# A change to a kernel

A Trainium2 kernel in raw Bass for eight cores. Each change is traced through the code before it is run; then its result is given, and at the end why.

## The inputs

From the reference program:

~~~python
kernel_name = 'mk_decoder_preln_d2_seqx_r8_15be74'
~~~

The reference program's inputs, by name, type and shape, before any split over the cores:

~~~text
x: float32 [4, 256, 256]
ctx_1024: float32 [4, 256, 128]
L0_attn_w_q: float32 [256, 256]
L0_attn_w_k: float32 [256, 256]
L0_attn_w_v: float32 [256, 256]
L0_attn_w_o: float32 [256, 256]
L0_xattn_in_proj_w: float32 [256, 128]
L0_xattn_conv_w: float32 [256, 1, 4]
L0_xattn_conv_b: float32 [256]
L0_xattn_x_proj_w: float32 [40, 256]
L0_xattn_dt_proj_w: float32 [256, 8]
L0_xattn_dt_proj_b: float32 [256]
L0_xattn_A_log: float32 [256, 16]
L0_xattn_D: float32 [256]
L0_ffn_c_fc: float32 [256, 1024]
L0_ffn_c_proj: float32 [256, 1024]
L1_attn_key: float32 [2, 256, 256]
L1_attn_value: float32 [2, 256, 256]
L1_attn_Wqkv: float32 [768, 256]
L1_attn_Wproj: float32 [256, 256]
L1_attn_bproj: float32 [256]
L1_xattn_Wq: float32 [256, 2048]
L1_xattn_Wk: float32 [128, 2048]
L1_xattn_Wv: float32 [128, 2048]
L1_xattn_Wo: float32 [2048, 256]
L1_xattn_gq: float32 [128]
L1_xattn_gk: float32 [128]
L1_ffn_wg: float32 [32, 256]
L1_ffn_w1: float32 [32, 256, 96]
L1_ffn_v1: float32 [32, 256, 96]
L1_ffn_w2: float32 [32, 96, 256]
~~~

## The kernel

This version passes the check below. Parts that the changes do not touch are left out, as marked.

~~~python
from contextlib import ExitStack
import concourse.bass as bass
from concourse import mybir
F32 = mybir.dt.float32
BF16 = mybir.dt.bfloat16
I32 = mybir.dt.int32
F32R = mybir.dt.float32r
ALU = mybir.AluOpType
ACT = mybir.ActivationFunctionType
AX = mybir.AxisListType
P = 128
B, S, D = 4, 256, 256
T = B * S // P
KD = D // P
TOK = B * S
CD = 128
H, HD = 16, 16
NS, DR, TAPS = 16, 8, 4
CSEG = S + TAPS - 1
F = 1024
KF = F // P
NCORES = 8
OH = H // B
# ... lines 24 to 26 left out
XW = XH * XD
# ... lines 28 to 31 left out
GT = GW // P
EPS = 1e-5
SBANKS = (0, 1)
DECAY_BANKS = (3, 6)
PAIRS = P // (2 * HD)
WO_BANKS = (4, 5, 0, 1)
GATED_BANKS = (0, 1, 4, 5)
CONTEXT_BANKS = ((6, 7), (2, 3))
# ... lines 40 to 45 stand in the diff
ROOT_FACTOR = ROOT_PART ** 5 * 3 / 8
NEG = -1e30
CPC = TAPS + 3 + NS
CREDIT = 4
class Own:
    def __init__(self, eng, sem):
        self.eng, self.sem, self.n = eng, sem, 0
    def __call__(self, ins):
# ... lines 54 to 56 left out
def decoder(nc, a, out, b_scratch):
    with ExitStack() as ctx:
# ... lines 59 to 62 left out
        bank = [ctx.enter_context(nc.psum_tensor(f"bank{i}", [P, 512], F32)) for i in range(8)]
# ... lines 64 to 76 left out
        mv = sb("mv", [P, T, 2])
        nv = sb("nv", [P, T])
        ny = sb("ny", [P, T])
        nt = sb("nt", [P, T])
# ... lines 81 to 83 left out
        QK = sb("QK", [P, 2, KD, TOK])
        QT, KT = QK[:, 0], QK[:, 1]
        ATTN = sb("ATTN", [P, 4224])
        V = ATTN[:, 0:2176].rearrange("p (t h d) -> p t h d", t=T, h=H)
# ... lines 88 to 91 left out
        rden = sb("rden", [P, 2, H])
# ... lines 93 to 102 left out
        CTXP = sb("CTXP", [P, B * CSEG])
        CTX = CTXP.rearrange("p (b l) -> p b l", b=B)
        CF = sb("CF", [P, KD, F])
        CPT = sb("CPT", [P, KF, D], BF16)
# ... lines 107 to 125 left out
        QS = CPT[:].rearrange("p k n -> p (k n)").bitcast(F32)[:, 0:B * P].rearrange("p (b q) -> p b q", b=B)
        ATO = sb("ATO", [P, B * OH, HD])
# ... lines 128 to 130 left out
        rdo = sb("rdo", [P, B * OH])
        VV = ATTN[:, 0:2 * XW].rearrange("p (t n) -> p t n", t=2)
        WKV = QK[:].rearrange("p a k n -> p (a k n)").rearrange("p (w n) -> p w n", w=2)
        KTC = QK[:].rearrange("p a k n -> p (a k n)").rearrange("p (h s) -> p h s", h=XH)
# ... lines 135 to 137 left out
        QO = X[:].rearrange("p t e -> p (t e)").rearrange("p (h b q) -> p h b q", h=OH, b=B)
# ... lines 139 to 156 left out
        CP = shared("CP", [P, KF, D])
# ... lines 158 to 163 left out
        inw = shared("inw", [P, KD, CD])
# ... lines 165 to 179 left out
        CFR = shared("CFR", [P, KD, F], F32R)
# ... lines 181 to 193 left out
        W2 = [w.rearrange("p (i e) -> p i e", e=D) for w in (W2A[:], CF[:].rearrange("p k n -> p (k n)"), KRAW[1])]
        together = (("inw", "pch_xpw"), ("own", "dtw"), ("wa", "wp", "bp", "gqk_wg"), ("we5", "we6"), ("w2_1", "w2_2"))
        group = {n: g for g in together for n in g}
        first = {n: group.get(n, (n,))[0] for n in a}
        whole = {n: 16 * len(group.get(n, (n,))) for n in a}
        load_sems = {n: sem(f"load_{n}") for n in a if first[n] == n}
        load = {n: load_sems[first[n]] for n in a}
# ... lines 201 to 204 left out
        def ev(name):
            if name not in names:
                names[name] = sem(name)
            return names[name]
# ... lines 209 to 213 left out
        def _(sp):
            def get(name, dst):
                sp.dma_start(dst, a[name]).then_inc(load[name], 16)
            get("inw", inw[:])
            get("pch_xpw", pch_xpw[:])
            get("x", X[:])
            get("ctxT", CTX[:, :, TAPS - 1:])
            get("w0", W0.rearrange("p k n -> p (k n)").rearrange("p (j k o) -> p j k o", j=4, k=KD))
            get("own", own_[:])
            get("dtw", dtw[3 * 2 * NS:, :])
            get("cf", CF[:])
            get("cp", CP[:])
            get("wa", WA[:])
            get("wp", WP[:])
            get("bp", bp[:])
            get("gqk_wg", gqk_wg[:])
            sp.wait_ge(ev("xd"), 2)
            sp.dma_start(b_scratch, XR[0:NS, :]).then_inc(ev("b_saved"), 16)
            sp.wait_ge(ev("b_saved"), 16)
            for n in range(NS):
                if n == 1:
                    sp.wait_ge(ev("dt_sum"), KD)
                if n >= len(BROWS):
# ... lines 237 to 244 stand in the diff
            get("wo", WO)
            sp.wait_ge(ev("pj_mm"), T)
            get("we4", WE[4])
            sp.wait_ge(ev("xn_t"), 8)
            get("we5", WE[5])
            get("we6", WE[6])
            sp.wait_ge(ev("kv_mm3"), 2)
            sp.wait_ge(ev("q_mm3"), 2)
            for g in range(4):
                get("we%d" % g, WE[g])
            get("w2_0", W2[0])
            sp.wait_ge(ev("s_mm3"), 8)
            get("we7", WE[7])
            sp.wait_ge(ev("kt_mm"), XH // 2)
            get("w2_1", W2[1])
            get("w2_2", W2[2])
            for name in load:
                sp.wait_ge(load[name], whole[name])
            sp.wait_ge(ev("x_final"), 1)
            sp.dma_start(out, XO[:]).then_inc(ev("stored"), 16)
            sp.wait_ge(ev("stored"), 16)
        @block.gpsimd
        def _(pool):
            own = Own(pool, own_p)
            pool.sem_inc(ev("y_acc"), CREDIT)
# ... lines 270 to 286 left out
            pool.wait_ge(load["inw"], whole["inw"])
            pool.wait_ge(load["pch_xpw"], whole["pch_xpw"])
# ... lines 289 to 294 left out
            def root(n, y, v):
                pool.wait_ge(ev("var"), n)
                pool.tensor_tensor(y, v, mhalf[:, 0:v.shape[-1]], ALU.pow).then_inc(ev("root"), 1)
            own(pool.memset(BC[:], 0.0))
            own(pool.tensor_tensor(comb[:], identf[:, 0:2 * NS], identf[:, 2 * NS:4 * NS], ALU.add))
            own(pool.tensor_tensor(comb[:], comb[:], identf[:, 4 * NS:6 * NS], ALU.add))
# ... lines 301 to 304 left out
            for j in range(4):
                pool.tensor_scalar(T2f[:, j * KD * D:(j + 1) * KD * D], W0f[:, j * KD * D:(j + 1) * KD * D],
                                   sw[:, j:j + 1], MAGIC, ALU.mult, ALU.add).then_inc(ev("w0_scaled"), 1)
# ... lines 308 to 313 left out
            for j in range(4):
                pool.tensor_scalar(W0T[:, j].rearrange("p k o -> p (k o)"), T2f[:, j * KD * D:(j + 1) * KD * D], -MAGIC,
                                   1.0, ALU.add, ALU.mult).then_inc(ev("w0t"), 1)
            pool.wait_ge(load["own"], whole["own"])
            for c in range(2):
                cs = slice(c * 512, c * 512 + 512)
# ... lines 320 to 328 left out
            def scan_inputs(m):
                n, half = m // 2, slice(m % 2 * 512, m % 2 * 512 + 512)
                pool.wait_ge(ev("b_row%d" % (n % len(BROWS))), 16 * (n // len(BROWS) + 1))
                if m >= 2:
                    pool.wait_ge(ev("scan"), CREDIT + 2 * (m - 2) + KD)
                pool.tensor_tensor(DBU[m % 2], DTU[:, :, half],
                                   BROWS[n % len(BROWS)][:, half].unsqueeze(1).broadcast_to([P, KD, 512]), ALU.mult
                                   ).then_inc(ev("dbu"), 1)
            def sum_states(m):
                pool.wait_ge(ev("cm"), CREDIT + m + 1)
                pool.wait_ge(ev("y_acc"), CREDIT + m)
                ys = Y[:, :, m % 2 * 512:m % 2 * 512 + 512]
                pool.tensor_tensor(ys, ys, PROD[:, m % 2].rearrange("p (k b) l -> p k (b l)", k=KD), ALU.add
                                   ).then_inc(ev("y_acc"), 1)
            pool.wait_ge(ev("dt_sum"), KD)
            half = slice(TOK // 2, TOK)
            pool.tensor_tensor(DTU[:, 0, half], DT[:, 0, half], U[:, 0, half], ALU.mult).then_inc(ev("dt_ready"), 1)
            pool.wait_ge(ev("dt_ready"), 2)
            scan_inputs(0)
            scan_inputs(1)
            for k in range(KD):
                own(pool.tensor_scalar(Y[:, k, :], U[:, k, :], pch[:, k, TAPS + 1:TAPS + 2], 1.0, ALU.mult, ALU.mult))
            for m in range(2 * NS):
                if m + 2 < 2 * NS:
# ... lines 353 to 362 stand in the diff
                if i >= 2:
                    pool.wait_ge(ev("qz_t"), i - 1)
                pool.tensor_scalar(QZ[:, i % 2, :], SQ[:, i % 2, :], -MAGIC, 1.0, ALU.add, ALU.mult
                                   ).then_inc(ev("qz"), 1)
                pool.wait_ge(ev("norm_root"), 1)
                t, q = i // 4, i % 4
                keys = KRAW[t][:, q * 512:q * 512 + 512].rearrange("p (h d) -> p h d", h=4)
                norms = rk[:, t * XH + 4 * q:t * XH + 4 * q + 4].unsqueeze(2).broadcast_to([P, 4, XD])
                pool.tensor_tensor(keys, keys, norms, ALU.mult).then_inc(ev("kn"), 1)
                if i == 5:
                    pool.wait_ge(ev("w_hi"), 1)
                    pool.tensor_tensor(WA2[1][:], WA[:], WA2[0][:].bitcast(F32), ALU.subtract).then_inc(ev("w_lo"), 1)
            root(5, ny[:, lo], nv[:, lo])
            root(6, ny[:, hi], nv[:, hi])
            root(7, ny[:, 0:1], nv[:, 0:1])
            root(8, ny[:, 0:1], nv[:, 0:1])
        @block.scalar
# ... lines 380 to 385 stand in the diff
            act.wait_ge(load["w0"], whole["w0"])
            for j in range(4):
                act.activation(U.rearrange("p k n -> p (k n)")[:, j * KD * D:(j + 1) * KD * D],
                               W0f[:, j * KD * D:(j + 1) * KD * D],
                               ACT.Abs, accum_out=absW[:, j:j + 1]).then_inc(ev("abs_w"), 1)
            act.wait_ge(ev("abs_w"), 4)
            act.wait_ge(load["cf"], whole["cf"])
            act.activation(U.rearrange("p k n -> p (k n)"), CF[:].rearrange("p k n -> p (k n)"), ACT.Abs,
                           accum_out=absW[:, 4:5]).then_inc(ev("abs_w"), 1)
            act.wait_ge(ev("abs_w"), 5)
            act.wait_ge(load["cp"], whole["cp"])
            act.activation(U.rearrange("p k n -> p (k n)"), CP[:].rearrange("p k n -> p (k n)"), ACT.Abs,
                           accum_out=absW[:, 5:6]).then_inc(ev("abs_w"), 1)
            act.wait_ge(ev("abs_w"), 6)
            for c in range(2):
                for k in range(KD):
                    act.wait_ge(ev("conv_mm"), 2 * c + k + 1)
                    act.activation(U[:, k, c * 512:c * 512 + 512], bank[4 + 2 * c + k][:], ACT.Silu,
                                   bias=pch[:, k, TAPS:TAPS + 1]).then_inc(ev("u"), 1)
            def x_rows(c):
                act.wait_ge(ev("xp_mm"), c + 1)
                act.activation(XR[:, c * 512:c * 512 + 512], bank[4 + 2 * c][0:3 * 2 * NS + DR, :], ACT.Copy
# ... lines 408 to 416 left out
            act.wait_ge(ev("xq_t"), 1)
            act.activation(XQT[:, 0, :], bank[0][:].bitcast(BF16), ACT.Copy).then_inc(ev("xqt"), 1)
            x_rows(1)
            magnitudes(0)
            for c in range(2):
                act.wait_ge(ev("sbc_mm"), c + 1)
                act.activation(SBC[:, c * 512:c * 512 + 512], bank[2 + c][:], ACT.Copy).then_inc(ev("sbc"), 1)
# ... lines 424 to 429 stand in the diff
                act.wait_ge(ev("qk_mm0"), 4 + i + 1)
# ... lines 431 to 438 stand in the diff
                    t = 2 * i + j
                    ins = act.activation(V[:, t, :, 0:HD], bank[2 + i][:, j * D:(j + 1) * D].rearrange(
                        "p (h d) -> p h d", h=H), ACT.Copy, scale=co[:, t:t + 1])
                ins.then_inc(ev("v_out0"), 1)
            def exponentials(b, u):
                g, nk = H * b + u, 1 + u % 2
                act.wait_ge(ev("mx0"), g + 1)
                act.wait_ge(ev("t_mm0"), CREDIT + g - 1)
                sbank = bank[SBANKS[u % len(SBANKS)]]
                for j in range(2):
                    ins = act.activation(PR[:, u % 2, j, 0:nk * P], sbank[:, j * S:j * S + nk * P], ACT.Exp,
                                         bias=mx[:, u % 4, j:j + 1])
                ins.then_inc(ev("exp0"), 1)
            def probs_out(b, u):
                g, nk = H * b + u, 1 + u % 2
                act.wait_ge(ev("t_mm0"), CREDIT + g + 1)
                act.wait_ge(ev("o_mm0"), CREDIT + g - 1)
                act.activation(PT[:, u % 2, :, 0:nk, :], bank[2][:].rearrange(
                    "p (j k q) -> p j k q", j=2, k=2)[:, :, 0:nk, :], ACT.Copy).then_inc(ev("pt0"), 1)
            def decay(m):
                half = slice(m % 2 * 512, m % 2 * 512 + 512)
                for k in range(KD):
                    act.wait_ge(ev("scan"), CREDIT + 2 * m + k - 1)
                    act.activation(DECAY[k][:].rearrange("p (b l) -> p b l", b=2)[:, :, 1:],
                                   DT[:, k, half].rearrange("p (b l) -> p b l", b=2)[:, :, 1:],
                                   ACT.Exp, scale=A2[:, k, m // 2:m // 2 + 1]).then_inc(ev("da"), 1)
            for i in range(4):
                values_out(i)
            act.wait_ge(ev("v_out0"), 4)
            act.wait_ge(ev("dt_relu"), 4)
            for k in range(KD):
                act.activation(DECAY[k][:].rearrange("p (b l) -> p b l", b=2)[:, :, 0], onesf[:, 0:2], ACT.Copy,
                               scale=0.0)
            def key_rows(n):
                b, hp = n // (H // 2), n % (H // 2)
                if n % (H // 2 * 2) == 0:
                    act.wait_ge(ev("k_out"), 2 + b)
                if n >= PAIRS:
                    act.wait_ge(ev("s_mm0"), CREDIT + 2 * (n - PAIRS) + 2)
                act.activation(KM[:, hp % PAIRS, :], KT[:, hp // PAIRS, b * S:(b + 1) * S], ACT.Copy,
# ... lines 479 to 484 left out
            for g in range(H * B):
                exponentials(g // H, g % H)
                if g >= 1:
                    probs_out((g - 1) // H, (g - 1) % H)
                if g % 2 == 0 and g // 2 + 2 < H // 2 * B:
                    key_rows(g // 2 + 2)
                if g % 2 == 0 and g:
# ... lines 492 to 500 stand in the diff
                for j in range(4):
                    h = 4 * q + j
                    ins = act.activation(sqj[:, j % 2, j // 2 * XD:(j // 2 + 1) * XD], KRAW[t][:, h * XD:(h + 1) * XD],
# ... lines 504 to 521 stand in the diff
                act.wait_ge(ev("ln1"), half + 1)
# ... lines 523 to 532 stand in the diff
                    act.wait_ge(ev("xn_t"), 4 * (L - 2) + n + 1)
                    act.activation(XN2[0][:, n % 2, n // 2 * 512:n // 2 * 512 + 512], bank[XN_BANKS[L][n]][:], ACT.Copy
                                   ).then_inc(ev("xn_hi"), 1)
            act.wait_ge(ev("gated"), B)
            for u in range(4, 7):
                context(u)
            high(2, 0)
            context(7)
            for i in range(T + 2):
                if i == 3:
                    act.wait_ge(load["wa"], whole["wa"])
                    act.activation(WA2[0][:], WA[:], ACT.Copy).then_inc(ev("w_hi"), 1)
# ... lines 545 to 552 left out
                    act.wait_ge(ev("relu"), i + 1)
                    act.activation(SQ[:, i % 2, :], RL[:, i % 2, :], ACT.Square).then_inc(ev("square"), 1)
                    if i == 0:
                        high(2, 1)
                if i >= 2:
                    t = i - 2
                    act.wait_ge(ev("qz_t"), t + 1)
                    if t >= 2:
# ... lines 561 to 566 stand in the diff
                act.activation(KTC[:, 2 * p:2 * p + 2, :].rearrange("p h s -> p (h s)"), bank[KT_BANKS[p]][:], ACT.Copy,
                               scale=g2[:]).then_inc(ev("kt_out"), 1)
            high(3, 0)
            for p in range(XH // 4):
                cross_keys_out(p)
            high(3, 1)
            for c in range(2):
                act.wait_ge(ev("kv_mm3"), c + 1)
                act.activation(KV3[:, c * 512:c * 512 + 512], bank[4 + c][:], ACT.Copy).then_inc(ev("kv_out3"), 1)
            def own_exp(u):
# ... lines 577 to 579 left out
                for j in range(2):
                    ins = act.activation(PR[:, u % 2, j, :], bank[1 + u % 3][:, j * S:(j + 1) * S], ACT.Exp,
                                         bias=mx[:, u % 4, j:j + 1])
                ins.then_inc(ev("exp3"), 1)
            def own_probs_out(u):
# ... lines 585 to 587 left out
                act.activation(PT[:, u % 2], bank[6 + u % 2][:].rearrange("p (j k q) -> p j k q", j=2, k=2), ACT.Copy
# ... lines 589 to 597 left out
            for c in range(4):
                act.wait_ge(ev("cq_mm"), c + 1)
                act.activation(QTC[:, 4 * c:4 * c + 4, :].rearrange("p h q -> p (h q)"), bank[4 + c][:], ACT.Copy
# ... lines 601 to 604 left out
            def cross_exp(p):
# ... lines 606 to 608 left out
                for j in range(2):
                    h = 2 * p + j
                    ins = act.activation(PR[:, p % 2, j, :], bank[(2, 3, 0)[p % 3]][:, j * S:(j + 1) * S], ACT.Exp,
                                         bias=nb[:, p % 4, j:j + 1], scale=rs[:, h:h + 1], accum_out=den[:, h:h + 1])
                ins.then_inc(ev("cross_exp"), 1)
            def cross_probs_out(p):
# ... lines 615 to 617 left out
                act.activation(PT[:, p % 2], bank[4 + p % 2][:].rearrange("p (j k q) -> p j k q", j=2, k=2), ACT.Copy
                               ).then_inc(ev("cross_pt"), 1)
            def cross_heads_out(p):
# ... lines 621 to 623 left out
                act.activation(OT[:, p % 2].rearrange("p j q -> p (j q)"), bank[6 + p % 2][:, 0:2 * P], ACT.Copy
                               ).then_inc(ev("cross_ot"), 1)
            for p in range(XH // 2 + 2):
                if p < XH // 2:
                    cross_exp(p)
                if 1 <= p <= XH // 2:
                    cross_probs_out(p - 1)
                if p >= 2:
# ... lines 632 to 637 stand in the diff
                    act.wait_ge(ev("moe_h"), g - 1)
                act.activation(SG[:, g % 2, :], bank[2 + 2 * (g % 2)][:, 0:GW], ACT.Silu).then_inc(ev("moe_sg"), 1)
            def hidden_out(g):
                act.wait_ge(ev("moe_t_mm"), g + 1)
                if g >= 2:
                    act.wait_ge(ev("moe_y_mm"), g - 1)
                act.activation(HT3[:, g % 2, :], bank[6 + g % 2][:, 0:GW], ACT.Copy).then_inc(ev("moe_ht"), 1)
            for g in range(NG + 1):
# ... lines 646 to 650 left out
        def _(dve):
            own = Own(dve, own_v)
            def inverse_root(src, mul, add, out_scale, v, y, t, i):
                c = (ROOT_FACTOR * out_scale) ** -2
                own(dve.tensor_scalar(v, src, mul * c, add * c, ALU.mult, ALU.add))
                own(dve.tensor_scalar(i, v.bitcast(I32), 1, None, ALU.arith_shift_right))
                own(dve.tensor_scalar(y.bitcast(I32), i, -1.0, float(ROOT_BITS), ALU.mult, ALU.add))
                own(dve.tensor_tensor(t, y, y, ALU.mult))
                own(dve.scalar_tensor_tensor(t, t, -1.0, v, ALU.mult, ALU.mult))
                own(dve.scalar_tensor_tensor(y, t, ROOT_STEP1, y, ALU.add, ALU.mult))
                own(dve.tensor_tensor(t, y, y, ALU.mult))
                own(dve.scalar_tensor_tensor(t, t, -1.0, v, ALU.mult, ALU.mult))
                own(dve.scalar_tensor_tensor(t, t, ROOT_STEP2[0], t, ALU.add, ALU.mult))
                return dve.scalar_tensor_tensor(y, t, ROOT_STEP2[1], y, ALU.add, ALU.mult)
            def sums(tiles):
                for t in tiles:
                    ins = dve.bn_stats(stats[:, t, :], X[:, t, :])
                own(ins)
                for t in tiles:
                    ins = dve.bn_aggr(mv[:, t, :], stats[:, t, :])
                own(ins)
            def variance(n, v, src):
                dve.tensor_scalar(v, src, EPS, None, ALU.add).then_inc(ev("var"), 1)
                dve.wait_ge(ev("root"), n)
            def deviations(n, tiles):
                ts = slice(tiles[0], tiles[-1] + 1)
                variance(n, nv[:, ts], mv[:, ts, 1])
            def normalise(event, tiles):
                for t in tiles:
                    dve.tensor_scalar(XN[:, t, :], X[:, t, :], mv[:, t, 0:1], ny[:, t:t + 1], ALU.subtract, ALU.mult
                                      ).then_inc(ev(event), 1)
            halves = (range(T // 2), range(T // 2, T))
            def quantise(src):
                own(dve.tensor_reduce(am[:], src[:], AX.X, ALU.max, apply_absolute_value=True))
                own(dve.tensor_scalar(am[:], am[:], EPS, None, ALU.max))
# ... lines 686 to 688 left out
                for t in range(T):
                    ins = dve.tensor_scalar(src[:, t, :], src[:, t, :], sx[:, t:t + 1], MAGIC, ALU.mult, ALU.add)
# ... lines 691 to 697 left out
            for name in ("cm", "scan", "on0"):
                dve.sem_inc(ev(name), CREDIT)
            dve.wait_ge(load["x"], whole["x"])
            sums(range(T))
            own(inverse_root(mv[:, :, 1], 1.0, EPS, 1.0, nv[:], ny[:], nt[:], ni[:]))
            normalise("ln0", range(T))
            dve.wait_ge(ev("mean_mm"), 1)
            own(dve.tensor_scalar(swi[:, 0:4], bank[2][:, 0:4], 1.0 / (D * D), EPS, ALU.mult, ALU.max))
# ... lines 706 to 708 left out
            dve.wait_ge(load["own"], whole["own"])
# ... lines 710 to 714 left out
            def queries(i):
                dve.wait_ge(ev("qk_mm0"), i + 1)
                cs = slice(i // 2 * 512, i // 2 * 512 + 512)
                dve.scalar_tensor_tensor(QT[:, i % 2, cs], bank[i][:], cq[:, 0:1], SBC[:, cs], ALU.mult, ALU.mult
                                         ).then_inc(ev("q_raw"), 1)
            def b_and_c(c):
                cs = slice(c * 512, c * 512 + 512)
                dve.wait_ge(ev("xd"), c + 1)
                own(dve.tensor_copy(BCH[:, cs], XR[0:3 * 2 * NS, cs]))
                own(dve.scalar_tensor_tensor(BCF[:, cs], BCH[:, cs], cpart[:, 0:1], XR[0:3 * 2 * NS, cs],
                                             ALU.mult, ALU.add))
                own(dve.tensor_copy(BCH[:, cs], BCF[:, cs]))
                dve.scalar_tensor_tensor(BC[0:3 * 2 * NS, cs], BCH[:, cs], cpart[:, 1:2], BCF[:, cs], ALU.mult, ALU.add
                                         ).then_inc(ev("bc"), 1)
            def relu(c):
                for k in range(KD):
                    dve.wait_ge(ev("dt_abs"), 2 * c + k + 1)
                    dve.tensor_scalar(DT[:, k, c * 512:c * 512 + 512], bank[5 + 2 * c - k][:],
                                      pch[:, k, TAPS + 2:TAPS + 3], 0.0, ALU.add, ALU.max).then_inc(ev("dt_relu"), 1)
# ... lines 734 to 742 left out
            dve.tensor_scalar(T1, T2, 1.0, 1.0, ALU.add, ALU.subtract).then_inc(ev("dt_round"), 1)
# ... lines 744 to 750 left out
            for k in range(KD):
                ins = dve.tensor_tensor(DT[:, k], DT[:, k], T1[:, k], ALU.add)
            own(ins)
            for k in range(KD):
                dve.wait_ge(ev("dt_ln"), k + 1)
                dve.tensor_tensor(DT[:, k], DT[:, k], T3[:, k], ALU.add).then_inc(ev("dt_sum"), 1)
            dve.wait_ge(ev("dt_sum"), KD)
            half = slice(0, TOK // 2)
            dve.tensor_tensor(DTU[:, 0, half], DT[:, 0, half], U[:, 0, half], ALU.mult)
            dve.tensor_tensor(DTU[:, 1], DT[:, 1], U[:, 1], ALU.mult).then_inc(ev("dt_ready"), 1)
            def maxima(b, u):
                nk = 1 + u % 2
                sbank = bank[SBANKS[u % len(SBANKS)]]
                dve.wait_ge(ev("s_mm0"), CREDIT + H * b + u + 1)
                dve.tensor_reduce(mx[:, u % 4, :], sbank[:].rearrange("p (j k) -> p j k", j=2)[:, :, 0:nk * P],
                                  AX.X, ALU.max, negate=True).then_inc(ev("mx0"), 1)
            def scan(m):
                dve.wait_ge(ev("dbu"), m + 1)
                dve.wait_ge(ev("cm"), CREDIT + m)
                for k in range(KD):
                    dve.wait_ge(ev("da"), 2 * m + k + 1)
                    dve.tensor_tensor_scan(ST[:, k], DECAY[k][:], DBU[m % 2][:, k], 0.0, ALU.mult, ALU.add
                                           ).then_inc(ev("scan"), 1)
            def read_out(m):
                dve.wait_ge(ev("c_mm"), m + 1)
                dve.wait_ge(ev("scan"), CREDIT + 2 * m + KD)
                dve.wait_ge(ev("y_acc"), CREDIT + m - 1)
# ... lines 778 to 780 left out
            def attention_out(b, qt):
                dve.wait_ge(ev("o_mm0"), CREDIT + H * b + H - 1 + qt)
                if b == 0:
                    dve.wait_ge(ev("b_saved"), 16)
                o = bank[4 + qt][:, 0:H * (HD + 1)].rearrange("p (h d) -> p h d", h=H)
                own(dve.reciprocal(rden[:, qt], o[:, :, HD]))
                dve.tensor_tensor(ATT[:, 2 * b + qt, :].rearrange("p (h d) -> p h d", h=H), o[:, :, 0:HD],
                                  rden[:, qt].unsqueeze(2).broadcast_to([P, H, HD]), ALU.mult
                                  ).then_inc(ev("on0"), 1)
            def ahead(g):
                if g < H * B:
                    maxima(g // H, g % H)
            ahead(0)
            ahead(1)
            for m in range(2 * NS):
                ahead(2 * m + 2)
                scan(m)
                if m and 2 * m % H == 0:
                    attention_out(2 * m // H - 1, 0)
                ahead(2 * m + 3)
                read_out(m)
                if m and 2 * m % H == 0:
                    attention_out(2 * m // H - 1, 1)
            dve.wait_ge(ev("mean_mm"), 2)
            own(dve.tensor_scalar(swi[:, 4:6], bank[6][:, 4:6], 1.0 / (D * F), EPS, ALU.mult, ALU.max))
            dve.reciprocal(sw[:, 4:6], swi[:, 4:6]).then_inc(ev("scales"), 1)
            attention_out(B - 1, 0)
            attention_out(B - 1, 1)
            dve.wait_ge(ev("on0"), CREDIT + 2 * B)
# ... lines 810 to 815 stand in the diff
                    for j in range(2):
                        t = 2 * i + j
# ... lines 818 to 828 stand in the diff
            for b in range(B):
                dve.wait_ge(ev("sz"), 2 * b + 2)
                dve.tensor_tensor(gt[:, b], Y[:, :, b * S:(b + 1) * S], zs[:, b], ALU.mult
                                  ).then_inc(ev("gated"), 1)
            def add_gated(batches):
                for b in batches:
                    dve.wait_ge(ev("gated_t"), b + 1)
                    ins = dve.tensor_tensor(X[:, 2 * b:2 * b + 2, :], X[:, 2 * b:2 * b + 2, :],
                                            bank[GATED_BANKS[b]][:].rearrange("p (t e) -> p t e", t=2), ALU.add)
                own(ins)
            def low(L, half):
                for n in (2 * half, 2 * half + 1):
                    part = (slice(None), n % 2, slice(n // 2 * 512, n // 2 * 512 + 512))
                    dve.wait_ge(ev("xn_hi"), 4 * (L - 2) + n + 1)
                    dve.tensor_tensor(XN2[1][part], bank[XN_BANKS[L][n]][:], XN2[0][part].bitcast(F32), ALU.subtract
# ... lines 844 to 852 stand in the diff
            normalise("ln", halves[1])
            def root(src, out_scale, n, dst):
                inverse_root(src, 1.0 / XD, EPS, out_scale, src, dst, nwt[:, 0:n], nwi[:, 0:n]
                             ).then_inc(ev("norm_root"), 1)
            dve.wait_ge(load["gqk_wg"], whole["gqk_wg"])
            dve.tensor_tensor(g2[:], gqk[:, 0:1], gqk[:, 1:2], ALU.mult).then_inc(ev("g2"), 1)
            dve.wait_ge(ev("ssk"), 8)
            root(ssk[:], 1.0, 2 * XH, rk[:])
            for i in range(T + 3):
                if i < T:
                    dve.wait_ge(ev("relu"), i + 1)
                    own(dve.tensor_reduce(rm[:, i:i + 1], RL[:, i % 2, :], AX.X, ALU.max))
                    own(dve.tensor_scalar(rm[:, i:i + 1], rm[:, i:i + 1], rm[:, i:i + 1], EPS, ALU.mult, ALU.max))
# ... lines 866 to 868 left out
                    dve.tensor_scalar(SQ[:, i % 2, :], SQ[:, i % 2, :], rx[:, i:i + 1], MAGIC, ALU.mult, ALU.add
# ... lines 870 to 872 left out
                if i >= 3:
                    t = i - 3
                    if i == T:
                        dve.wait_ge(ev("ffn_out"), T // 2)
                        sums(halves[0])
                    elif i == T + 1:
                        deviations(5, halves[0])
                    elif i == T + 2:
                        normalise("ln", halves[0])
                    dve.wait_ge(ev("qz"), t + 1)
                    dve.wait_ge(ev("pj_mm"), t + 1)
                    dve.scalar_tensor_tensor(X[:, t, :], bank[6 + t % 2][:, 0:D], co2[:, t:t + 1], X[:, t, :],
                                             ALU.mult, ALU.add).then_inc(ev("ffn_out"), 1)
            dve.wait_ge(ev("ffn_out"), T)
            sums(halves[1])
            low(3, 0)
            deviations(6, halves[1])
            normalise("ln", halves[1])
            dve.wait_ge(load["own"], whole["own"])
            own(dve.tensor_scalar(XO[:], X[:, 0, :], own_[:, 0:1], None, ALU.mult))
            dve.scalar_tensor_tensor(XO[:], X[:, 1, :], own_[:, 1:2], XO[:], ALU.mult, ALU.add).then_inc(ev("own_x"), 1)
            dve.wait_ge(ev("own_x"), 1)
            low(3, 1)
            def own_queries(c):
                dve.wait_ge(ev("q_mm3"), c + 1)
                q = bank[6 + c][:].rearrange("p (b h n) -> p b h n", b=2, h=2)
                dst = QS[:, 2 * c:2 * c + 2, :]
                own(dve.tensor_scalar(dst, q[:, :, 0, :], own_[:, 0:1], None, ALU.mult))
                own(dve.scalar_tensor_tensor(dst, q[:, :, 1, :], own_[:, 1:2], dst, ALU.mult, ALU.add))
                for h in range(OH):
                    dve.tensor_scalar(QO[:, h, 2 * c:2 * c + 2], dst, own_[:, 2 + h:3 + h], None, ALU.mult
# ... lines 904 to 917 left out
            o = bank[4][:, 0:B * OH * (HD + 1)].rearrange("p (h d) -> p h d", h=B * OH)
            own(dve.reciprocal(rdo[:], o[:, :, HD]))
            dve.tensor_tensor(ATO[:], o[:, :, 0:HD], rdo[:].unsqueeze(2).broadcast_to([P, B * OH, HD]), ALU.mult
# ... lines 921 to 924 left out
            own(dve.tensor_tensor(XO[:], XO[:], bank[1][:, 0:D], ALU.add))
            def own_layernorm(xt_bank, n):
                own(dve.bn_stats(stats[:, 0, :], XO[:]))
                own(dve.bn_aggr(mv[:, 0, :], stats[:, 0, :]))
                variance(6 + n, nv[:, 0:1], mv[:, 0, 1:2])
                dve.tensor_scalar(XNO[:], XO[:], mv[:, 0, 0:1], ny[:, 0:1], ALU.subtract, ALU.mult
# ... lines 931 to 934 left out
            def query_norms(c):
                heads = slice(c * XH // 2, (c + 1) * XH // 2)
                dve.wait_ge(ev("sq_mm"), 2 * c + 2)
                own(dve.tensor_copy(ssq[:, heads], bank[c][:, heads]))
                root(ssq[:, heads], float(XD) ** -0.5, XH // 2, rs[:, heads])
# ... lines 940 to 962 left out
            own(dve.tensor_tensor(XO[:], XO[:], bank[1][:, 0:D], ALU.add))
# ... lines 964 to 966 left out
            dve.tensor_scalar(GL[:], bank[1][:, 0:E], gm[:, 0:1], None, ALU.add).then_inc(ev("gate_sub"), 1)
            dve.wait_ge(ev("gate_exp"), 1)
            own(dve.tensor_reduce(gm[:, 0:1], GS[:], AX.X, ALU.add))
# ... lines 970 to 974 left out
            own(dve.tensor_reduce(gm[:, 1:2], GS[:], AX.X, ALU.add))
# ... lines 976 to 986 left out
            dve.tensor_tensor(XO[:], XO[:], bank[0][:, 0:D], ALU.add).then_inc(ev("x_final"), 1)
        @block.tensor
        def _(pe):
# ... lines 990 to 995 left out
            for name in ("s_mm0", "t_mm0", "o_mm0"):
                pe.sem_inc(ev(name), CREDIT)
            pe.wait_ge(consts, 1)
            def keep_clock(n, b):
                for _ in range(n):
                    mm(bank[b][:], identb[:], identb[:].unsqueeze(1).broadcast_to([P, 4, P]))
            for k in range(KD):
                keep_clock((8, 1)[k], 3)
# ... lines 1004 to 1007 left out
            keep_clock(3, 3)
            pe.wait_ge(load["ctxT"], whole["ctxT"])
# ... lines 1010 to 1052 left out
            pe.wait_ge(load["dtw"], whole["dtw"])
# ... lines 1054 to 1078 left out
            def scores(b, u):
# ... lines 1080 to 1082 left out
                pe.wait_ge(ev("km"), H // 2 * b + hp + 1)
                if b % 2 == 0 and u == 0:
                    pe.wait_ge(ev("q_out0"), 2 + b)
                pe.wait_ge(ev("exp0"), CREDIT + H * b + u - len(SBANKS) + 1)
# ... lines 1087 to 1091 left out
                ins.then_inc(ev("s_mm0"), 1)
            def transposes(b, u):
                nk = 1 + u % 2
                pe.wait_ge(ev("exp0"), CREDIT + H * b + u + 1)
                pe.wait_ge(ev("pt0"), CREDIT + H * b + u)
# ... lines 1097 to 1101 left out
            def values(b, u):
                hp, qt = u // 2, u % 2
                nk = 1 + qt
                pe.wait_ge(ev("pt0"), CREDIT + H * b + u + 1)
                if hp == 0:
                    pe.wait_ge(ev("on0"), CREDIT + 2 * b - 1 + qt)
# ... lines 1108 to 1112 left out
                ins.then_inc(ev("o_mm0"), 1)
            def c_rows(m):
                pe.wait_ge(ev("cm"), CREDIT + m)
# ... lines 1116 to 1120 left out
            keep_clock(12, 0)
# ... lines 1122 to 1124 left out
            keep_clock(12, 2)
            for g in range(H * B):
                if g + 2 < H * B:
                    scores((g + 2) // H, (g + 2) % H)
                transposes(g // H, g % H)
                if g >= 1:
                    values((g - 1) // H, (g - 1) % H)
                if g % 2 == 0 and g:
                    c_rows(g // 2)
            pe.wait_ge(ev("abs_w"), 6)
            pe.wait_ge(ev("scan"), CREDIT + 2 * KD * NS)
# ... lines 1136 to 1154 stand in the diff
            pe.wait_ge(ev("xqt"), 4)
            for i in range(4):
                for j in range(2):
                    t = 2 * i + j
                    for k in range(KD):
# ... lines 1160 to 1166 stand in the diff
                pe.wait_ge(ev("gated"), b + 1)
                for l in range(2):
                    for k in range(KD):
                        ins = pe.transpose(bank[GATED_BANKS[b]][:, l * D + k * P:l * D + (k + 1) * P],
                                           gt[:, b, k, l * P:(l + 1) * P], identf[:])
                ins.then_inc(ev("gated_t"), 1)
            def transpose_xn(L, half):
                for k in range(KD):
                    n = 2 * half + k
                    for t in range(4):
                        if k == 0:
                            pe.wait_ge(ev("ln"), T * (L - 2) + 4 * half + t + 1)
                        ins = pe.transpose(bank[XN_BANKS[L][n]][:, t * P:(t + 1) * P],
                                           XN[:, 4 * half + t, k * P:(k + 1) * P], identf[:])
# ... lines 1181 to 1184 left out
            for u in range(4, 7):
                context(u)
            transpose_xn(2, 0)
            context(7)
            pe.wait_ge(ev("ck_out"), 7)
            keep_clock(8, 6)
            pe.wait_ge(ev("ffn_w"), 2)
            for i in range(T + 3):
                if i < T:
# ... lines 1194 to 1197 left out
                    for c in range(2):
                        for k in range(KD):
                            for j in range(2):
                                ins = mm(bank[2 * (i % 2) + c][:], XN2[j][:, k, i * P:(i + 1) * P],
                                         CFR[:, k, c * 512:c * 512 + 512], k + j == 0, k + j == KD)
# ... lines 1203 to 1215 left out
                if i >= 3:
# ... lines 1217 to 1222 left out
                    for k in range(KF):
                        ins = mm(bank[6 + t % 2][:, 0:D], HT[:, t % 2, k, :], CPT[:, k, :], k == 0, k == KF - 1)
# ... lines 1225 to 1242 left out
            for c in range(2):
                split_ready(3, 4 * c)
                for name, first, cols in (("kv_mm3", 4, slice(OW, 3 * OW)), ("q_mm3", 6, slice(0, 2 * OW))):
# ... lines 1246 to 1300 left out
            pe.wait_ge(load["wp"], whole["wp"])
# ... lines 1302 to 1315 left out
            pe.wait_ge(load["wq"], whole["wq"])
# ... lines 1317 to 1348 left out
            def cross_heads(p):
# ... lines 1350 to 1352 left out
                for j in range(2):
                    h = 2 * p + j
                    for k in range(2):
                        ins = mm(bank[6 + p % 2][:, j * P:(j + 1) * P], VV[:, k, h * XD:(h + 1) * XD],
# ... lines 1357 to 1379 left out
            pe.wait_ge(load["wo"], whole["wo"])
# ... lines 1381 to 1389 left out
            keep_clock(14, 4)
            own_transpose(2, bank[0])
            pe.wait_ge(load["gqk_wg"], whole["gqk_wg"])
# ... lines 1393 to 1395 left out
            def gate_up(g):
                pe.wait_ge(load["we%d" % g], whole["we%d" % g])
# ... lines 1398 to 1410 left out
            def down(g):
                pe.wait_ge(ev("moe_ht"), g + 1)
                for j in range(GT):
                    i = GT * g + j
                    if i % 8 == 0:
                        pe.wait_ge(load["w2_%d" % (i // 8)], whole["w2_%d" % (i // 8)])
# ... lines 1417 to 1428 left out
def kernel(**inputs):
    import numpy as np
    import concourse.bacc as bacc
    from concourse.bass_utils import run_bass_kernel_spmd
    v = {k: np.asarray(x) for k, x in inputs.items()}
    def rows(w, tiles):
        return w.reshape(tiles, P, -1).transpose(1, 0, 2)
    w0 = np.stack([rows(v["L0_attn_w_" + j].T, KD) for j in "qkvo"], axis=1)
    chan = np.concatenate([v["L0_xattn_conv_w"][:, 0, :], v["L0_xattn_conv_b"][:, None], v["L0_xattn_D"][:, None],
                           v["L0_xattn_dt_proj_b"][:, None], v["L0_xattn_A_log"]], axis=1)
    xp = v["L0_xattn_x_proj_w"].T
# ... lines 1440 to 1445 stand in the diff
        "pch_xpw": rows(np.concatenate([chan] + 3 * [xp[:, DR:]] + [xp[:, :DR]], axis=1), KD),
        "dtw": v["L0_xattn_dt_proj_w"].T,
        "cf": rows(v["L0_ffn_c_fc"], KD),
        "cp": rows(v["L0_ffn_c_proj"].T, KF),
        "bp": v["L1_attn_bproj"][None, :],
# ... lines 1451 to 1457 stand in the diff
    shared |= {"w2_%d" % i: w2[i] for i in range(3)}
    shared = {n: np.ascontiguousarray(x) for n, x in shared.items()}
    wqkv = v["L1_attn_Wqkv"].reshape(OH, B, 3, HD, D)
    wproj = v["L1_attn_Wproj"].T.reshape(B, OW, D)
    row = np.arange(P)
    pairs = (row[:, None] // (2 * HD) == np.arange(PAIRS)).astype(np.float32)
    cores = []
    for core in range(NCORES):
        batch, half = divmod(core, 2)
        order = [(batch + i) % B for i in range(B)]
        wq, wk, wv = (wqkv[:, batch, j].reshape(OW, D).T for j in range(3))
        own = np.zeros((P, 8), np.float32)
        own[:, half] = 1
# ... lines 1471 to 1474 left out
        cores.append({
            "x": rows(v["x"][order].reshape(TOK, D), T),
            "ctxT": v["ctx_1024"][order].transpose(2, 0, 1),
            "wa": rows(np.concatenate([wq, wk, wv], axis=1), KD),
            "wp": rows(wproj[order].reshape(D, D), KD),
            "own": np.concatenate([own, pairs], axis=1),
        })
    cores = [shared | {n: np.ascontiguousarray(x) for n, x in c.items()} for c in cores]
# ... lines 1483 to 1490 left out
    return np.concatenate([r.results[c]["out_dram"] for c in range(NCORES)]).reshape(B, S, D)
~~~

## The check

Each version is built for the chip and then run in the instruction-level simulator with its race detector on. The run must end, and the outputs must be finite and agree with the reference within bounds. A version can fail by a data race, a semaphore race, a deadlock, NaN or inf, wrong values, a read of memory that it has not written, or a refusal by the build. The simulator fills memory that was never written with NaN and refuses most reads of bytes that still belong to an earlier tile. The race detector takes semaphore waits and drains, with what follows from them, as order. Queue order serves between TensorE's matmuls and transposes, except in the row-tile case below; on another engine it does not order a compute instruction's write after an earlier compute instruction's read, whatever the distance. It also counts as data races, when nothing orders them, two engines on one PSUM bank and 32-partition quadrant, reads included; two matmuls from different row tiles of one tiling mode into one bank and quadrant; and two Pool instructions in which different Q7 cores both read or both write the same 16 partitions, the cores being counted from each operand's start partition. A wait on an engine's compute instruction covers its earlier compute instructions. Most reads of SBUF or PSUM bytes last written under another tensor's name are refused, padding included.

## Change 1, to the kernel above

~~~diff
--- before.py
+++ after.py
@@ -40,6 +40,7 @@
 KT_BANKS = (4, 5, 4, 5, 2, 3, 2, 3)
 XN_BANKS = {2: (0, 1, 6, 7), 3: (0, 1, 2, 3)}
 MAGIC = 1.5 * 2.0 ** 23
+UNITS = ((0, 0), (0, 2), (1, 0), (1, 2), (0, 1), (0, 3), (1, 1), (1, 3))
 ROOT_BITS = 0x5F1FFFF9
 ROOT_STEP1, ROOT_PART = 2.38924456, 0.703952253
 ROOT_STEP2 = (10 / (3 * ROOT_PART ** 2), 5 / ROOT_PART ** 4)
@@ -237,8 +238,10 @@
                     sp.wait_ge(ev("dbu"), 2 * (n - len(BROWS)) + 2)
                 sp.dma_start(BROWS[n % len(BROWS)], b_scratch[n:n + 1, :].broadcast_to([P, TOK])
                              ).then_inc(ev("b_row%d" % (n % len(BROWS))), 16)
-            sp.wait_ge(ev("s_mm0"), CREDIT + 16 * B)
-            get("wkv", WKV)
+            parts = QK[:].rearrange("p a k (b n) -> p (a k) b n", b=B)
+            for name, batches in (("wkv_a", slice(0, B - 1)), ("wkv_b", slice(B - 1, B))):
+                sp.wait_ge(ev("s_mm0"), CREDIT + H * batches.stop)
+                get(name, parts[:, :, batches, :])
             sp.wait_ge(ev("gated_t"), B)
             get("wq", WQ[:])
             sp.wait_ge(ev("qz"), T)
@@ -353,10 +356,22 @@
                     scan_inputs(m + 2)
                 sum_states(m)
             lo, hi = slice(0, T // 2), slice(T // 2, T)
+            def values_out(u):
+                t, q = UNITS[u]
+                pool.wait_ge(ev("cv_mm"), u + 1)
+                pool.tensor_copy(VV[:, t, q * 512:q * 512 + 512], bank[CONTEXT_BANKS[u % 2][1]][:]
+                                 ).then_inc(ev("vv_out"), 1)
+            pool.wait_ge(ev("o_mm0"), CREDIT + H * B)
+            values_out(0)
+            values_out(1)
             root(1, ny[:, lo], nv[:, lo])
             root(2, ny[:, hi], nv[:, hi])
+            for u in range(2, 6):
+                values_out(u)
             root(3, ny[:, lo], nv[:, lo])
+            values_out(6)
             root(4, ny[:, hi], nv[:, hi])
+            values_out(7)
             for i in range(T):
                 pool.wait_ge(ev("sq_round"), i + 1)
                 pool.tensor_scalar(co2[:, i:i + 1], rm[:, i:i + 1], 1.0 / 255.0, swi[:, 5:6], ALU.mult, ALU.mult)
@@ -380,6 +395,7 @@
         def _(act):
             for name in ("exp0", "pt0"):
                 act.sem_inc(ev(name), CREDIT)
+            act.preload_act_table(ACT.Silu)
             for k in range(KD):
                 act.wait_ge(ev("tap_t"), k + 1)
                 act.activation(TAPT[:, k].rearrange("p j n -> p (j n)"), bank[k][:], ACT.Copy).then_inc(ev("tapt"), 1)
@@ -424,6 +440,7 @@
             magnitudes(1)
             act.wait_ge(ev("dt_abs"), 4)
             act.wait_ge(ev("w0t"), 4)
+            act.preload_act_table(ACT.Exp)
             act.activation(T2, T1, ACT.Exp, scale=-1.0).then_inc(ev("dt_exp"), 1)
             act.activation(A2[:], pch[:, :, TAPS + 3:], ACT.Exp).then_inc(ev("a_exp"), 1)
             for i in range(4):
@@ -431,8 +448,10 @@
                 act.activation(KT[:, i % 2, i // 2 * 512:i // 2 * 512 + 512], bank[i][:], ACT.Copy, scale=swi[:, 1:2]
                                ).then_inc(ev("k_raw"), 1)
             act.wait_ge(ev("dt_exp"), 1)
+            act.preload_act_table(ACT.Ln)
             for k in range(KD):
                 act.activation(T3[:, k, :], T2[:, k, :], ACT.Ln, bias=onesf[:, 0:1]).then_inc(ev("dt_ln"), 1)
+            act.preload_act_table(ACT.Exp)
             def values_out(i):
                 act.wait_ge(ev("v_mm0"), i + 1)
                 for j in range(2):
@@ -492,9 +511,8 @@
                     decay(g // 2)
             probs_out(B - 1, H - 1)
             def context(u):
-                t, q = u // 4, u % 4
+                t, q = UNITS[u]
                 act.wait_ge(ev("cv_mm"), u + 1)
-                act.activation(VV[:, t, q * 512:q * 512 + 512], bank[CONTEXT_BANKS[u % 2][1]][:], ACT.Copy)
                 act.activation(KRAW[t][:, q * 512:q * 512 + 512], bank[CONTEXT_BANKS[u % 2][0]][:], ACT.Copy
                                ).then_inc(ev("ck_out"), 1)
                 act.wait_ge(ev("ck_out"), u + 1)
@@ -504,18 +522,22 @@
                                          ACT.Square, accum_out=ssk[:, t * XH + h:t * XH + h + 1])
                 ins.then_inc(ev("ssk"), 1)
                 act.wait_ge(ev("ssk"), u + 1)
+            act.preload_act_table(ACT.Silu)
+            act.wait_ge(ev("o_mm0"), CREDIT + 16 * B)
+            context(0)
             act.wait_ge(ev("scales"), 2)
             for raw, j in ((CP, 5), (CF, 4)):
                 act.activation(raw[:], raw[:], ACT.Copy, scale=sw[:, j:j + 1], bias=MAGIC).then_inc(ev("ffn_scaled"), 1)
-            act.wait_ge(ev("o_mm0"), CREDIT + 16 * B)
-            context(0)
             act.wait_ge(ev("xq_t"), 3)
             act.activation(XQT[:, 0, :], bank[0][:].bitcast(BF16), ACT.Copy).then_inc(ev("xqt"), 1)
-            for n, (raw, dst) in enumerate(((CP, CPT), (CF, CFR))):
+            context(1)
+            def ternary(n):
+                raw, dst = ((CP, CPT), (CF, CFR))[n]
                 act.wait_ge(ev("ffn_scaled"), n + 1)
                 if n == 1:
                     act.wait_ge(ev("ffn_w"), 1)
                 act.activation(dst[:], raw[:], ACT.Sign, bias=minus_magic[:]).then_inc(ev("ffn_w"), 1)
+            ternary(0)
             def gates(half):
                 if half == 0:
                     act.wait_ge(ev("y_acc"), CREDIT + 32)
@@ -523,10 +545,10 @@
                 for t in range(half * T // 2, (half + 1) * T // 2):
                     act.activation(T2.rearrange("p k n -> p (k n)")[:, t * D:(t + 1) * D], X[:, t, :], ACT.Silu,
                                    scale=ny[:, t:t + 1], bias=nt[:, t:t + 1]).then_inc(ev("sz"), 1)
-            context(1)
             gates(0)
+            ternary(1)
+            gates(1)
             context(2)
-            gates(1)
             context(3)
             def high(L, half):
                 for n in (2 * half, 2 * half + 1):
@@ -561,6 +583,7 @@
                         act.wait_ge(ev("pj_mm"), t - 1)
                     act.activation(HT[:, t % 2].rearrange("p k n -> p (k n)"), bank[4 + t % 2][:].bitcast(BF16),
                                    ACT.Copy).then_inc(ev("ht"), 1)
+            act.preload_act_table(ACT.Exp)
             act.wait_ge(ev("g2"), 1)
             def cross_keys_out(p):
                 act.wait_ge(ev("kt_mm"), p + 1)
@@ -632,6 +655,7 @@
                     cross_heads_out(p - 2)
             act.wait_ge(ev("gate_sub"), 1)
             act.activation(GS[:], GL[:], ACT.Exp).then_inc(ev("gate_exp"), 1)
+            act.preload_act_table(ACT.Silu)
             def silu(g):
                 act.wait_ge(ev("moe_gu_mm"), g + 1)
                 if g >= 2:
@@ -810,6 +834,11 @@
             quantise(ATT)
             own(dve.tensor_scalar(co[:], si[:], swi[:, 3:4], None, ALU.mult))
             xqt_high(4)
+            def shift_rows(half, tiles):
+                ts = slice(tiles[0], tiles[-1] + 1)
+                dve.wait_ge(ev("root"), half + 1)
+                dve.scalar_tensor_tensor(nt[:, ts], mv[:, ts, 0], -1.0, ny[:, ts], ALU.mult, ALU.mult
+                                         ).then_inc(ev("ln1"), 1)
             for tiles in halves:
                 for i in range(tiles[0] // 2, tiles[-1] // 2 + 1):
                     dve.wait_ge(ev("wo_mm"), i + 1)
@@ -818,11 +847,13 @@
                         ins = dve.scalar_tensor_tensor(X[:, t, :], bank[WO_BANKS[i]][:, j * D:(j + 1) * D],
                                                        co[:, t:t + 1], X[:, t, :], ALU.mult, ALU.add)
                 own(ins)
+                if tiles[0]:
+                    shift_rows(0, halves[0])
                 sums(tiles)
-                deviations(1 + tiles[0] // (T // 2), tiles)
                 ts = slice(tiles[0], tiles[-1] + 1)
-                dve.scalar_tensor_tensor(nt[:, ts], mv[:, ts, 0], -1.0, ny[:, ts], ALU.mult, ALU.mult
-                                         ).then_inc(ev("ln1"), 1)
+                dve.tensor_scalar(nv[:, ts], mv[:, ts, 1], EPS, None, ALU.add).then_inc(ev("var"), 1)
+                if tiles[0]:
+                    shift_rows(1, halves[1])
             zs = T2.rearrange("p k n -> p (k n)").rearrange("p (b k l) -> p b k l", b=B, k=KD)
             gt = T1.rearrange("p k n -> p (k n)").rearrange("p (b k l) -> p b k l", b=B, k=KD)
             dve.wait_ge(ev("y_acc"), CREDIT + 32)
@@ -844,9 +875,10 @@
                                       ).then_inc(ev("xn_lo"), 1)
             add_gated(range(B // 2))
             sums(halves[0])
-            deviations(3, halves[0])
+            dve.tensor_scalar(nv[:, 0:T // 2], mv[:, 0:T // 2, 1], EPS, None, ALU.add).then_inc(ev("var"), 1)
+            add_gated(range(B // 2, B))
+            dve.wait_ge(ev("root"), 3)
             normalise("ln", halves[0])
-            add_gated(range(B // 2, B))
             sums(halves[1])
             deviations(4, halves[1])
             low(2, 0)
@@ -1136,19 +1168,23 @@
             mm(bank[6][:, 4:6], onesf[:], absW[:, 4:6]).then_inc(ev("mean_mm"), 1)
             values(B - 1, H - 1)
             def context(u):
-                t, q = u // 4, u % 4
+                t, q = UNITS[u]
                 if u == 0:
+                    pe.wait_ge(load["wkv_a"], whole["wkv_a"])
                     pe.wait_ge(ev("scales"), 2)
                     pe.wait_ge(ev("cm"), CREDIT + 32)
                 elif u > 1:
                     pe.wait_ge(ev("ck_out"), u - 1)
+                    pe.wait_ge(ev("vv_out"), u - 1)
+                if u == 4:
+                    pe.wait_ge(load["wkv_b"], whole["wkv_b"])
                 rows = CTX[:, 0, TAPS - 1 + t * P:TAPS - 1 + (t + 1) * P]
                 for w in range(2):
                     ins = mm(bank[CONTEXT_BANKS[u % 2][w]][:], rows, WKV[:, w, q * 512:q * 512 + 512])
                 ins.then_inc(ev("cv_mm"), 1)
-            pe.wait_ge(load["wkv"], whole["wkv"])
             context(0)
             pe.wait_ge(ev("pt0"), CREDIT + H * B)
+            context(1)
             keep_clock(5, 2)
             transpose_xq(T)
             keep_clock(4, 2)
@@ -1160,7 +1196,7 @@
                         ins = mm(bank[WO_BANKS[i]][:, j * D:(j + 1) * D], XQT[:, k, t * P:(t + 1) * P], W0T[:, 3, k, :],
                                  k == 0, k == KD - 1)
                 ins.then_inc(ev("wo_mm"), 1)
-            for u in range(1, 4):
+            for u in range(2, 4):
                 context(u)
             gt = T1.rearrange("p k n -> p (k n)").rearrange("p (b k l) -> p b k l", b=B, k=KD)
             for b in range(B):
@@ -1440,6 +1476,7 @@
     w13 = np.stack([v["L1_ffn_" + j].transpose(1, 0, 2).reshape(KD, P, NG, GW) for j in ("w1", "v1")])
     we = w13.transpose(3, 2, 0, 1, 4)
     w2 = v["L1_ffn_w2"].reshape(3, NG * GT // 3, P, D).transpose(0, 2, 1, 3)
+    wkv = np.stack([v["L1_xattn_Wk"], v["L1_xattn_Wv"]], axis=1).reshape(CD, 2 * KD, B, -1)
     shared = {
         "w0": w0,
         "inw": rows(v["L0_xattn_in_proj_w"], KD),
@@ -1451,7 +1488,8 @@
         "gqk_wg": np.concatenate([v["L1_xattn_gq"][:, None], v["L1_xattn_gk"][:, None],
                                   rows(v["L1_ffn_wg"].T, KD).reshape(P, KD * E)], axis=1),
         "wq": rows(v["L1_xattn_Wq"], KD),
-        "wkv": np.stack([v["L1_xattn_Wk"], v["L1_xattn_Wv"]], axis=1),
+        "wkv_a": wkv[:, :, 0:B - 1],
+        "wkv_b": wkv[:, :, B - 1:],
         "wo": v["L1_xattn_Wo"].reshape(XH, XD, D).transpose(1, 0, 2),
     }
     shared |= {"we%d" % g: we[g] for g in range(NG)}
~~~

### Trace

1. The hunks in order.
- Constant `UNITS`: the order of eight (t, q) context units.
- SP: `wkv` becomes `wkv_a` (batches 0 to 2) and `wkv_b` (batch 3), written into `QK` through `parts` after `s_mm0`.
- Pool: new `values_out(u)`, which waits `o_mm0` once and `cv_mm`, reads `bank[CONTEXT_BANKS[u % 2][1]]`, writes `VV` and increments `vv_out`; interleaved with roots 1 to 4.
- ACT: several `preload_act_table` calls; `context` loses its `VV` copy and uses `UNITS`; `context(0)` precedes the `ffn_scaled` work, `context(1)` follows the `XQT` copy that waits for `xq_t` 3; `ternary` split, gates reordered.
- DVE: `shift_rows` and delayed root waits; `add_gated` of the second half is moved ahead of the first normalise.
- PE: `context(1)` is moved before `keep_clock(5, 2)`; waits on `vv_out`, `wkv_a`, `wkv_b`; the later range starts at 2.
- Host: `wkv` is reshaped and split into two inputs.

2. Load layout. `QK` holds 2*2*1024 = 4096 columns per partition. `parts` is 4 blocks of B=4 batches of 256. The host reshape `(CD, 2 * KD, B, -1)` gives [128, 4, 4, 256], the same flat order. `wkv_a` covers columns 0 to 767 of each 1024 block, `wkv_b` 768 to 1023. Does a unit before 4 read batch 3? Units 0 to 3 have q = 0, 2, 0, 2, so columns 0:512 and 1024:1536 of each 2048: the first 512 of a block. Unit 4 has q = 1, columns 512:1024, needing `wkv_b`, and `if u == 4: pe.wait_ge(load["wkv_b"], ...)` stands before it. Closed.

3. May `wkv_a` overwrite Q and K early? H = 16, and the wait is `CREDIT + H * batches.stop` = 4 + 48 = 52: all scores of batches 0 to 2. Those scores read `QT` columns under 768, and `KT` is read by ACT's `key_rows`, whose `km` the scores wait on. Batch 3 sits at 768 to 1023, written only at 4 + 64 = 68. Closed. The names are in `a`, and `first` and `whole` give each a group of one with 16.

4. Pool's new instruction. `pool.tensor_copy(VV[:, t, q * 512:q * 512 + 512], bank[CONTEXT_BANKS[u % 2][1]][:])`. The source comes from `bank = [ctx.enter_context(nc.psum_tensor(f"bank{i}", [P, 512], F32)) for i in range(8)]`. With `CONTEXT_BANKS = ((6, 7), (2, 3))`, u = 0 reads bank 7, u = 1 bank 3, u = 7 bank 3. Is a PSUM source legal on this engine? The Trainium skill's PSUM page says GpSimd has neither a PSUM read port nor a write port, and any GpSimd operation with a PSUM operand fails the back end's verifier. `pool` is the `@block.gpsimd` argument, and the operand is neither an SBUF alias nor in a conditional branch. All eight calls are emitted. The other Pool instructions printed (`DBU`, `Y`, `DTU`, `QZ`, `KRAW`, `ny` among them) use no bank. This is a refusal at build.

5. Semaphores around it, for a possible cycle. Pool waits `o_mm0` 68; PE reaches that with `values(B - 1, H - 1)` before `context(0)`. `values_out(1)` needs `cv_mm` 2, issued after `pt0` 68, which ACT's last `probs_out` supplies. Root 1 follows. Pool's `values_out(2)` to `(5)` precede root 3; they need `cv_mm` 6, so PE passes the `gated` loop. `gated` needs `sz`, hence `ln1` 1 and 2 from `shift_rows`, which need roots 1 and 2, already issued. PE `context(4)` needs `ck_out` 3 and `vv_out` 3; ACT gives the former with `context(2)`. `transpose_xn(2, 0)` needs `ln`, which needs root 3, issued after unit 5. Unit 7 needs `vv_out` 6 and lies after that transpose; root 4 needs DVE only, and `values_out(6)` has `cv_mm` 7 before it. No cycle.

6. PE reordering. Now PE runs `context(0)`, waits `pt0`, runs `context(1)`, then `keep_clock(5, 2)`. Unit 1 writes banks 2 and 3. `keep_clock` does `mm(bank[b][:], identb[:], ...)` with b = 2, so five matmuls go into bank 2. ACT's `context(1)` reads `bank[CONTEXT_BANKS[1][0]]`, which is bank 2, after `cv_mm` 2. Does anything put that read before the filler? PE's next `ck_out` wait is at u = 2, after both `keep_clock` calls. Nothing printed between `context(1)` and `keep_clock(5, 2)` waits. ACT moreover reaches `context(1)` only after `ev("xq_t"), 3`, whose increment comes from the later transpose. So the keys of unit 1 are overwritten by the first filler, and the second `keep_clock(4, 2)` can meet the ACT read in one bank: a second fault, seen only if the kernel runs.

7. DVE. `shift_rows(0, halves[0])` waits root 1, then reads `ny` of tiles 0 to 3. `var` 1 was incremented after the first half of `nv` was written; the second half goes to other columns, so `nv` is not overwritten. `sums(tiles)` writes `mv` of other tiles. Root 3's `nv[:, 0:T // 2]` is written after root 1 was waited for, and `ny` is rewritten after the gates: `gated_t` follows `gated`, which follows `sz` for the batches. `add_gated(range(B // 2, B))` alters tiles 4 to 7, while the first normalise reads 0 to 3. Closed.

8. ACT. `context` squares `KRAW` after its own `ck_out` wait. `ternary(1)` waits `ffn_w` 1 and `ffn_scaled` 2. PE's `context(0)` waits `scales` 2, after DVE read `bank[6][:, 4:6]`, so that bank is free. The table preloads write no tensor; the Trainium skill does not say more of this builder call, and it says the back end puts a load before any activation that needs one.

9. Weighing. The bank 2 overwrite of step 6 needs the simulator to see it. The Pool read of PSUM in step 4 stands in the instruction itself, for any schedule, and is met when the kernel is built, before anything runs. The forecast is a refusal by the build at the `tensor_copy` of `values_out` on Pool.

Verdict before the run: the build refuses it (chance of passing: 2 in 100).

### Result

The version was refused by the build.

~~~text
ValueError: I-448 (InstTensorCopy): ins[0], tensor 'bank7', is in PSUM, which the Pool engine (nc.gpsimd) cannot read or write, and the compiler refuses it. Issue this instruction on nc.vector or nc.scalar, or give it a tensor in SBUF
  line 1526, in kernel: decoder(nc, aps, out, b_scratch)
  line 269, in decoder: @block.gpsimd
  line 365, in _: values_out(0)
  line 362, in values_out: pool.tensor_copy(VV[:, t, q * 512:q * 512 + 512], bank[CONTEXT_BANKS[u % 2][1]][:]
~~~

## Why change 1 failed

Another version passed the same check. Against the failing version:

~~~diff
--- before.py
+++ after.py
@@ -40,7 +40,7 @@
 KT_BANKS = (4, 5, 4, 5, 2, 3, 2, 3)
 XN_BANKS = {2: (0, 1, 6, 7), 3: (0, 1, 2, 3)}
 MAGIC = 1.5 * 2.0 ** 23
-UNITS = ((0, 0), (0, 2), (1, 0), (1, 2), (0, 1), (0, 3), (1, 1), (1, 3))
+UNITS = ((0, 0), (0, 2), (0, 1), (0, 3), (1, 0), (1, 1), (1, 2), (1, 3))
 ROOT_BITS = 0x5F1FFFF9
 ROOT_STEP1, ROOT_PART = 2.38924456, 0.703952253
 ROOT_STEP2 = (10 / (3 * ROOT_PART ** 2), 5 / ROOT_PART ** 4)
@@ -356,22 +356,10 @@
                     scan_inputs(m + 2)
                 sum_states(m)
             lo, hi = slice(0, T // 2), slice(T // 2, T)
-            def values_out(u):
-                t, q = UNITS[u]
-                pool.wait_ge(ev("cv_mm"), u + 1)
-                pool.tensor_copy(VV[:, t, q * 512:q * 512 + 512], bank[CONTEXT_BANKS[u % 2][1]][:]
-                                 ).then_inc(ev("vv_out"), 1)
-            pool.wait_ge(ev("o_mm0"), CREDIT + H * B)
-            values_out(0)
-            values_out(1)
             root(1, ny[:, lo], nv[:, lo])
             root(2, ny[:, hi], nv[:, hi])
-            for u in range(2, 6):
-                values_out(u)
             root(3, ny[:, lo], nv[:, lo])
-            values_out(6)
             root(4, ny[:, hi], nv[:, hi])
-            values_out(7)
             for i in range(T):
                 pool.wait_ge(ev("sq_round"), i + 1)
                 pool.tensor_scalar(co2[:, i:i + 1], rm[:, i:i + 1], 1.0 / 255.0, swi[:, 5:6], ALU.mult, ALU.mult)
@@ -513,6 +501,7 @@
             def context(u):
                 t, q = UNITS[u]
                 act.wait_ge(ev("cv_mm"), u + 1)
+                act.activation(VV[:, t, q * 512:q * 512 + 512], bank[CONTEXT_BANKS[u % 2][1]][:], ACT.Copy)
                 act.activation(KRAW[t][:, q * 512:q * 512 + 512], bank[CONTEXT_BANKS[u % 2][0]][:], ACT.Copy
                                ).then_inc(ev("ck_out"), 1)
                 act.wait_ge(ev("ck_out"), u + 1)
@@ -1175,8 +1164,7 @@
                     pe.wait_ge(ev("cm"), CREDIT + 32)
                 elif u > 1:
                     pe.wait_ge(ev("ck_out"), u - 1)
-                    pe.wait_ge(ev("vv_out"), u - 1)
-                if u == 4:
+                if u == 2:
                     pe.wait_ge(load["wkv_b"], whole["wkv_b"])
                 rows = CTX[:, 0, TAPS - 1 + t * P:TAPS - 1 + (t + 1) * P]
                 for w in range(2):
@@ -1185,9 +1173,9 @@
             context(0)
             pe.wait_ge(ev("pt0"), CREDIT + H * B)
             context(1)
-            keep_clock(5, 2)
+            keep_clock(5, 0)
             transpose_xq(T)
-            keep_clock(4, 2)
+            keep_clock(4, 4)
             pe.wait_ge(ev("xqt"), 4)
             for i in range(4):
                 for j in range(2):
~~~

The fault is the new Pool helper: `pool.tensor_copy(VV[:, t, q * 512:q * 512 + 512], bank[CONTEXT_BANKS[u % 2][1]][:]`. With `CONTEXT_BANKS = ((6, 7), (2, 3))`, unit 0 picks index 0 and then element 1, so the source is `bank[7]`, a tensor made by `nc.psum_tensor`. The builder checks operands as it emits instructions, and the first call, `values_out(0)`, is refused: the message names `bank7` and ins[0]. The deciding rule is in the message (Pool cannot read or write PSUM), and the Trainium skill's PSUM page states the same. The other seven calls read bank 7 or bank 3 and would meet the same rule.

The repair deletes `values_out` and its eight calls from the Pool block. It puts `act.activation(VV[...], bank[CONTEXT_BANKS[u % 2][1]][:], ACT.Copy)` back into ACT's `context`, ahead of the `KRAW` copy that increments `ck_out`, and drops PE's wait on `vv_out`, which nothing increments any more. The `VV` copy then runs on an engine that has a PSUM port, and `ck_out`, attached to the later ACT instruction, covers both reads before PE reuses the banks. That cures the fault. The new `UNITS` order with `if u == 2`, and the filler banks 0 and 4, are not needed for this refusal.

On a chip. The build refuses this version, so no program exists and nothing reaches a chip.

The trace in hindsight. Step 4 decided it: it resolved the operand of `values_out(0)` to bank 7 and applied the PSUM rule to Pool. 

The result settles only that refusal. Step 6 named a second fault, not run here: `keep_clock(5, 2)` writes bank 2 after `context(1)` and before any `ck_out` wait, while ACT's `KRAW` copy of unit 1 still has to read bank 2. The passing version does not have it: the fillers use banks 0 and 4, and unit 1's results stay in banks 2 and 3. Step 5's finding of no cycle is likewise not run, and it leaned partly on transposes and waits left out of the print. Step 8 left the builder's preload call open; the passing version keeps those calls and passes.

To carry over. When a copy moves to another engine, resolve each operand to its memory and check that the engine has a port there, before tracing semaphores. When a matmul unit is issued earlier, check every filler matmul between it and its reader for the same bank.
